# A change to a kernel

A Trainium2 kernel in raw Bass. Each change is traced through the code before it is run; then its result is given, and at the end why.

## The inputs

From the reference program:

~~~python
kernel_name = 'mk_adj_resnorm_d4_adj_r2_2fde83'
~~~

The reference program's inputs, by name, type and shape:

~~~text
x: float32 [16, 512, 128]
adj: float32 [512, 512]
L0_gnn_weight: float32 [128, 128]
L0_gnn_bias: float32 [128]
L1_gnn_w3_w: float32 [128, 256]
L1_gnn_w3_b: float32 [128]
L1_gnn_u3_w: float32 [128, 128]
L1_gnn_u3_b: float32 [128]
L1_gnn_w4_w: float32 [128, 256]
L1_gnn_w4_b: float32 [128]
L1_gnn_w5_w: float32 [128, 256]
L1_gnn_w5_b: float32 [128]
L1_gnn_u5_w: float32 [128, 128]
L1_gnn_u5_b: float32 [128]
L2_gnn_W: float32 [128, 128]
L2_gnn_b: float32 [128]
L3_gnn_W: float32 [2, 128, 128]
L3_gnn_e: float32 [1, 128]
L3_gnn_bias: float32 [128]
~~~

## The kernel

This version passes the check below. Parts that the changes do not touch are left out, as marked.

~~~python
from contextlib import ExitStack
import concourse.bass as bass
from concourse import mybir
P = 128
B, N, D = 16, 512, 128
T = N // P
STEPS = 5
EPS_NORM, EPS_LN = 1e-12, 1e-5
NEG = -9000000000000000.0
LOWEST = -3.0e38
COUNT_CAP = 200.0
F32 = mybir.dt.float32
F32R = mybir.dt.float32r
BF16 = mybir.dt.bfloat16
I32 = mybir.dt.int32
ALU = mybir.AluOpType
ACT = mybir.ActivationFunctionType
L0, L2, L3 = 0, STEPS + 1, STEPS + 2
UNITS = B * (STEPS + 3)
LAST = B * STEPS
BLOCK = 32
BLOCKS = P // BLOCK
AFTER = B * (STEPS + 1)
SWAPPED_TO = LAST + 11
SWAPPED = [*range(B, SWAPPED_TO), *range(AFTER, AFTER + B)]
LAGS = {"turn": (0, 0, 0, 0), "add": (2, 1, None, None), "stats": (2, 1, 1, 1), "norm": (4, 3, 2, 2), "split": (5, 4, 12, None),
        "cross": (5, None, 10, None), "back": (6, None, 13, None)}
RING = 8
LAST_PROMPT = 10
IN_STEP = 10
SLOTS = UNITS + 1 + LAGS["norm"][3] + 1
def stage(u):
    return u // B
def is_step(u):
    return B <= u < AFTER
def is_inner(u):
    return B <= u < LAST
def turn_lag(u):
    if stage(u) == L0:
        return 2
    if not is_step(u):
        return 1
    k = u - LAST
    return 5 if u < SWAPPED_TO else 4 + k // 4 if k <= IN_STEP else k - 5
def lag(what, u):
    if what == "add" and B - 2 <= u < B:
        return 1
    if stage(u) == L0 and what in ("stats", "norm", "split", "cross", "back"):
        return LAGS[what][0] + max(0, u - LAST_PROMPT)
    if LAST <= u < SWAPPED_TO and what in ("stats", "norm", "split"):
        return LAGS[what][1] + 1
    return LAGS[what][0 if stage(u) == L0 else 1 if is_step(u) else stage(u) - L2 + 2]
NORMED = sorted((u for u in range(UNITS) if not is_inner(u)), key=lambda u: (u + turn_lag(u) + lag("stats", u), -u))
ADDED = [*range(B - 3), B - 2, B - 3, B - 1]
SPLIT = sorted((u for u in NORMED if stage(u) != L3), key=lambda u: u + turn_lag(u) + lag("split", u))
def norms_at(s, what):
    return [u for u in NORMED if lag(what, u) is not None and u + turn_lag(u) + lag(what, u) == s]
def by_dve(n):
    return T // 2 if n <= LAST_PROMPT or is_step(n) and n - LAST >= IN_STEP - 2 else 0
SHARED = [u for u in NORMED if by_dve(u)]
EPS_BY_DVE = [u for u in NORMED if LAST + IN_STEP - 2 <= u < UNITS - B or u >= UNITS - 2]
HALVES = (slice(0, T // 2), slice(T // 2, T))
ADJ_AT = 9
BEFORE_AT = 2
OWNER_AT = 4
WEIGHTS_AT = 13
CHOSEN_AT = [B + 10 + 3 * k for k in range(T)]
LATE_AT = [at + 2 for at in CHOSEN_AT]
VALUE_AT = [at + 2 for at in CHOSEN_AT]
SUM_AT = VALUE_AT[-1] + 4
WHOLE_AT = SUM_AT + T + 1
L2_AT = WHOLE_AT + T + 3
assert L2_AT + T <= 4 * B
DIAG_AT = LAST
DIAG_EXP_AT = AFTER + 3
EXP_AT = AFTER + 5
INV_AT = EXP_AT + T
MIX_AT = EXP_AT + T + 1
assert MIX_AT + T <= UNITS - B
DOWN_AT = 1 + LAGS["cross"][2]
OUT_AT = 1 + LAGS["norm"][3]
def turns_at(s):
    found = []
    if s == ADJ_AT:
        found.append(("adj", 0))
    if MIX_AT <= s < MIX_AT + T:
        found.append(("mix", s - MIX_AT))
    found += [("back", u) for u in norms_at(s, "cross") if stage(u) == L0]
    if s == BEFORE_AT:
        found.append(("before", 0))
    if s == OWNER_AT:
        found.append(("owner", 0))
    if WEIGHTS_AT <= s < WEIGHTS_AT + 2:
        found.append(("weights", s - WEIGHTS_AT))
    if s in CHOSEN_AT:
        found.append(("chosen", CHOSEN_AT.index(s)))
    if s in VALUE_AT:
        found.append(("value", VALUE_AT.index(s)))
    found += [("result", u) for u in norms_at(s, "turn") if SWAPPED_TO <= u < AFTER]
    return found
TURNS = [x for s in range(SLOTS) for x in turns_at(s)]
TURN_NO = {x: i for i, x in enumerate(TURNS)}
SWAP_LAG = 6
Z_BEHIND = 0
def swaps(u):
    return sum(v <= u and v % 2 == u % 2 for v in SWAPPED)
def swap_lag(u):
    return 3 if is_step(u) else DOWN_AT
def read_by_act(turn):
    return turn[0] == "back"
def reads(k):
    return sum(read_by_act(x) == read_by_act(TURNS[k]) for x in TURNS[:k + 1])
def split_by_dve(u):
    return sum(not LAST <= v < SWAPPED_TO for v in SPLIT[:nth(SPLIT, u)])
def nth(order, u):
    return order.index(u) + 1
def flat(v):
    return v.rearrange("p a n -> p (a n)")
def graph_layers(nc, x, adj, w0, b0, w3, b3, u3, ub3, w4, b4, w5, b5, u5, ub5, w2, b2, wl3, e, bl3, mix_dram, d_dram, swap_dram, out):
    with ExitStack() as ctx:
        def sb(name, shape, dt=F32):
            return ctx.enter_context(nc.sbuf_tensor(name, shape, dt))
        def sem(name):
            return ctx.enter_context(nc.semaphore(name))
        def bank(name):
            return ctx.enter_context(nc.psum_tensor(name, [P, N], F32))
        res = sb("res", [P, B, T, D])
        nat_hi = sb("nat_hi", [P, B, T, D], F32R)
        nat_lo = sb("nat_lo", [P, B, T, D], F32R)
        feat = sb("feat", [P, B, N])
        adj_hi = sb("adj_hi", [P, T, N], F32R)
        adj_lo = sb("adj_lo", [P, T, N], F32R)
        with nc.sbuf_tensor("mix", [P, T, N], F32) as mix:
            pass
        eye_hi = sb("eye_hi", [P, T, N], F32R)
        with nc.sbuf_tensor("chosen", [P, T, N], F32R) as chosen:
            pass
        with ExitStack() as again:
            _, d_cols = (again.enter_context(nc.sbuf_tensor(n, [P, w], F32)) for n, w in (("above_d_cols", (T - 1) * N), ("d_cols", N)))
        eye_lo = sb("eye_lo", [P, T, N], F32R)
        later = sb("later", [P, T, N])
        with nc.sbuf_tensor("rows", [P, T, N], F32) as rows:
            pass
        with nc.sbuf_tensor("share_rows", [P, 2, N], F32) as share_rows:
            pass
        feat_hi, feat_lo, reset_hi, reset_lo = (sb(n, [P, N], F32R) for n in ("feat_hi", "feat_lo", "reset_hi", "reset_lo"))
        agg_hi = sb("agg_hi", [P, 2, N], F32R)
        with nc.sbuf_tensor("agg_all", [P, 2, N], F32) as agg_all:
            pass
        agg_lo = sb("agg_lo", [P, 2, N], F32R)
        gate_r = sb("gate_r", [P, 2, N])
        gate_z = sb("gate_z", [P, 2, N])
        cand = sb("cand", [P, 2, N])
        W_R, W_ZR, W_H, U_GATE, U_CAND = range(5)
        w_hi = sb("w_hi", [P, 5, D], F32R)
        w_lo = sb("w_lo", [P, 5, D], F32R)
        W_L0, W_L2, W_L3, W_SELF = range(4)
        with ExitStack() as again:
            _, owner_hi, owner_lo = (again.enter_context(nc.sbuf_tensor(n, [P, w * P], t))
# ... lines 160 to 167 left out
        B_R, B_Z, B_H = range(3)
# ... lines 169 to 178 left out
        row_sum, row_max, exp_sum, diag, lowest = (sb(n, [P, T]) for n in
                                                          ("row_sum", "row_max", "exp_sum", "diag", "lowest"))
        d_block, d_turned = sb("d_block", [P, BLOCK]), sb("d_turned", [P, BLOCK])
        row_d = d_block[:, 0:T]
        shares = d_block[:, 2 * T:4 * T].rearrange("p (a t) -> p a t", a=2)
        SHARE_DIAG, SHARE_REST = range(2)
        before, upto = (gate_r[:, 1, i:i + 1] for i in range(2))
        kcol_int = gate_r[:, 1, 4:5].bitcast(I32)
        kcol, e_col = sb("kcol", [P, 1]), sb("e_col", [P, 1])
        ranks = flat(later[:, :, :]).bitcast(BF16)
        count, mask = ranks[:, 0:T * N], ranks[:, T * N:2 * T * N]
        late = mask
        kk_int = feat[:, 12, 0:P].bitcast(I32)
        kk = feat[:, 12, P:2 * P]
        owner = feat[:, 13, 0:P]
        tri = feat[:, 14, 0:P // 2].bitcast(BF16)
        raw = flat(gate_z[:, :, :])
        RAW_W3, RAW_W4, RAW_W5, RAW_U3, RAW_U5 = 0, 2 * D, 4 * D, 6 * D, 7 * D
        raw2 = cand[:, 0, 2 * D:3 * D]
# ... lines 198 to 226 left out
        x_hi_made, x_lo_made = sem("x_hi_made"), sem("x_lo_made")
        agg_done, agg_hi_made, agg_lo_made = sem("agg_done"), sem("agg_hi_made"), sem("agg_lo_made")
        gate_done = sem("gate_done")
        z_done, cand_done = sem("z_done"), sem("cand_done")
        feat_hi_made, feat_lo_made = sem("feat_hi_made"), sem("feat_lo_made")
        r_made = sem("r_made")
        reset_made, reset_hi_made, reset_lo_made = sem("reset_made"), sem("reset_hi_made"), sem("reset_lo_made")
        z_made, cand_made = sem("z_made"), sem("cand_made")
        diff_made, move_made, state_made = sem("diff_made"), sem("move_made"), sem("state_made")
        turned = sem("turned")
        weighed = sem("weighed")
        result_made, result_lo_made = sem("result_made"), sem("result_lo_made")
        swapped, swap_hi_made, swap_lo_made = sem("swapped"), sem("swap_hi_made"), sem("swap_lo_made")
        swap_out, swap_in = ([sem(f"{n}{i}") for i in range(2)] for n in ("swap_out", "swap_in"))
        turn_read, turn_read_act, rows_read = sem("turn_read"), sem("turn_read_act"), sem("rows_read")
        squared, length_made, shift_made = sem("squared"), sem("length_made"), sem("shift_made")
        seeded, bias_seeded, bits_set = sem("seeded"), sem("bias_seeded"), sem("bits_set")
        half_done, eps_added, last_normed = sem("half_done"), sem("eps_added"), sem("last_normed")
        mean_negated = sem("mean_negated")
        statted, aggregated = sem("statted"), sem("aggregated")
        rstd_made = sem("rstd_made")
        normed, normed_act = sem("normed"), sem("normed_act")
        split_hi_made, split_lo_made = sem("split_hi_made"), sem("split_lo_made")
        l2_hi_made, mix_hi_made = sem("l2_hi_made"), sem("mix_hi_made")
        def sums(n):
            return res[:, n % B, :, :] if n < AFTER else layer_ps[n % 4][:, :].rearrange("p (t d) -> p t d", t=T)
        def last_sums():
            one, two = layer_ps[(UNITS - 1) % 4], agg_ps[UNITS % 2]
            return [ps[:, :].rearrange("p (t d) -> p t d", t=T)[:, part, :] for ps, part in zip((one, two), HALVES)]
        def wait_normed(eng, u):
            if by_dve(u):
                eng.wait_ge(normed, nth(SHARED, u))
            if by_dve(u) < T:
                eng.wait_ge(normed_act, nth(NORMED, u))
        block = ctx.enter_context(nc.Block())
        @block.sync
        def _(sp):
            def col(v):
                return v.rearrange("(d o) -> d o", o=1)
            def row(v):
                return v.rearrange("(o d) -> o d", o=1)
            def load_x(b):
                sp.dma_start(res[:, b, :, :], x[b].rearrange("(p t) d -> p t d", t=T)).then_inc(x_in[b], 16)
            for t in range(T):
                if t == T // 2:
# ... lines 272 to 282 left out
            sp.dma_start(raw2, w2).then_inc(param_in, 16)
            for b, at in ((b2, C_L2), (bl3, C_L3)):
                sp.dma_start(bias_rows[:, at, :], row(b).to_broadcast([P, D])).then_inc(param_in, 16)
            for i, v in enumerate((b3, b4, b5, ub3, ub5)):
                sp.dma_start(bias_raw[:, i:i + 1], col(v)).then_inc(param_in, 16)
            sp.dma_start(e_col[:, :], e.rearrange("o k -> k o")).then_inc(param_in, 16)
            sp.dma_start(e_last[:, :], e[0:1, P - 1:P].to_broadcast([P, 1])).then_inc(param_in, 16)
            for b in range(5, B):
                load_x(b)
            sp.wait_ge(eye_lo_made, T)
            sp.dma_start(adj_hi[:, :, :].bitcast(F32), eye_hi[:, :, :].bitcast(F32)).then_inc(adj_copied, 16)
            sp.dma_start(adj_lo[:, :, :].bitcast(F32), eye_lo[:, :, :].bitcast(F32)).then_inc(adj_copied, 16)
            cells = mix_dram.rearrange("n m -> (n m)")[0:N * N:N + 1].rearrange("(p t) -> p t", t=T)
            def swap(u):
                sp.wait_ge(swapped, nth(SWAPPED, u))
                sp.dma_start(swap_dram[u % B], cand[:, u % 2, :]).then_inc(swap_out[u % 2], 16)
            def swap_back(u):
                sp.wait_ge(swap_out[u % 2], 16 * swaps(u))
                if swaps(u) > 1:
                    sp.wait_ge(swap_in[u % 2], 16 * BLOCKS * (swaps(u) - 1))
                if u >= AFTER:
                    if u - B >= SWAPPED_TO:
                        sp.wait_ge(turn_read, reads(TURN_NO["result", u - B]))
                blocks = swap_dram[u % B].rearrange("(a i) (k q d) -> a q i k d", a=BLOCKS, q=BLOCKS, k=T)
                for j in range(BLOCKS):
                    part = slice(j * BLOCK, (j + 1) * BLOCK)
                    if u < AFTER:
                        to = nat_lo[part, u % B, :, :].rearrange("i k (a d) -> i k a d", a=BLOCKS).bitcast(F32)
                        sp.dma_start(to, blocks[:, j].rearrange("a i k d -> i k a d")).then_inc(swap_in[u % 2], 16)
                    else:
                        to = feat[part, u % B, :].rearrange("d (k q i) -> d k q i", k=T, q=BLOCKS)
                        rows_of = swap_dram[u % B].rearrange("(q d) (k a i) -> a d k q i", q=BLOCKS, k=T, a=BLOCKS)
                        sp.dma_start(to, rows_of[j]).then_inc(swap_in[u % 2], 16)
            def slot(s):
                for u in SWAPPED:
                    if u + swap_lag(u) == s:
                        swap(u)
                for u in SWAPPED:
                    if u + swap_lag(u) + 1 == s:
                        swap_back(u)
                if s - 1 in VALUE_AT:
                    k = VALUE_AT.index(s - 1)
                    sp.wait_ge(max_made, k + 1)
                    sp.dma_start(mix_dram.rearrange("(p t) m -> p t m", t=T)[:, k, :], mix[:, k, :]).then_inc(mix_stored, 16)
                k = s - LATE_AT[-1] - 1
                if 0 <= k < T:
                    sp.wait_ge(late_added, T)
                    if k:
                        sp.wait_ge(rows_again, 16 * k)
                    sp.dma_start(later[:, k, :], adj.rearrange("(p t) m -> t p m", t=T)[k]).then_inc(rows_again, 16)
                if s == LATE_AT[-1] + 1:
                    sp.dma_start(w_all[:, W_SELF, :], wl3[0]).then_inc(last_in, 16)
                    sp.dma_start(w_all[:, W_L3, :], wl3[1]).then_inc(last_in, 16)
                if s == SUM_AT + 2:
                    sp.wait_ge(const_made, consts)
                    sp.wait_ge(mix_stored, 16 * T)
                    sp.dma_start(diag[:, :], cells, allow_slow_non_contiguous=True).then_inc(diag_in, 16)
                if s == WHOLE_AT + 1:
                    sp.wait_ge(d_block_turned, 1)
                    for a in range(BLOCKS):
                        sp.dma_start(d_dram[0].rearrange("(t a i) -> a t i", a=BLOCKS, i=BLOCK)[a],
                                     d_turned[a * BLOCK:a * BLOCK + T, :]).then_inc(d_stored, 16)
                if s == WHOLE_AT + 3:
                    sp.wait_ge(d_stored, 16 * BLOCKS)
                    sp.wait_ge(turned, TURN_NO["value", T - 1] + 1)
                    sp.dma_start(d_cols[:, :], d_dram[0:1, :].to_broadcast([P, N])).then_inc(d_cols_in, 16)
                if s == L2_AT:
                    sp.wait_ge(diag_in, 16)
                    sp.dma_start(cells, lowest[:, :], allow_slow_non_contiguous=True).then_inc(diag_cut, 16)
                k = s - L2_AT - T
                if 0 <= k < T:
                    sp.wait_ge(diag_cut, 16)
                    sp.wait_ge(l2_lo_made, T)
                    sp.dma_start(later[:, k, :], mix_dram.rearrange("(p t) m -> t p m", t=T)[k]).then_inc(mix_loaded, 16)
                if s == INV_AT + 1:
                    sp.wait_ge(mix_loaded, 16 * T)
                    sp.wait_ge(d_block_turned, 2)
                    for a in range(BLOCKS):
                        sp.dma_start(mix_dram[0:2].rearrange("r (t a i) -> a (r t) i", a=BLOCKS, i=BLOCK)[a],
                                     d_turned[a * BLOCK + 2 * T:a * BLOCK + 4 * T, :]).then_inc(shares_stored, 16)
                if s == INV_AT + 3:
                    sp.wait_ge(shares_stored, 16 * BLOCKS)
                    sp.wait_ge(gate_done, AFTER)
                    sp.wait_ge(cand_done, AFTER - B)
                    sp.dma_start(share_rows[:, :, :], mix_dram[0:2, :].rearrange("(o a) n -> o a n", o=1)
                                 .to_broadcast([P, 2, N])).then_inc(share_rows_in, 16)
                u = s - OUT_AT
                if UNITS - B <= u < UNITS - 1:
                    wait_normed(sp, u)
                    sp.dma_start(out[u % B].rearrange("(p t) d -> p t d", t=T), res[:, u % B, :, :]).then_inc(stored, 16)
            for s in range(SLOTS):
                slot(s)
            sp.wait_ge(last_normed, 1)
            sp.dma_start(out[B - 1].rearrange("(p t) d -> p t d", t=T), res[:, B - 1, :, :]).then_inc(stored, 16)
            sp.wait_ge(stored, 16 * B)
        PARAMS = 15 * 16
        @block.scalar
        def _(act):
            act.wait_ge(const_made, consts)
            act.activation(exp_sum[:, 0:1], neg[:, :], ACT.Sigmoid)
            for t in range(T):
                if t == 1:
                    act.wait_ge(x_in[0], 16)
                    act.activation(nat_hi[:, 0, :, :], res[:, 0, :, :], ACT.Copy).then_inc(x_hi_made, 1)
                act.wait_ge(eye_turned, t + 1)
                act.activation(eye_hi[:, :, t * P:(t + 1) * P], prep_ps[t][:, :].rearrange("p (k i) -> p k i", k=T),
                               ACT.Copy).then_inc(eye_hi_made, 1)
            for b in range(1, 3):
                act.wait_ge(x_in[b], 16)
                act.activation(nat_hi[:, b, :, :], res[:, b, :, :], ACT.Copy).then_inc(x_hi_made, 1)
            def norm(n, first, end):
                i = NORMED.index(n)
                act.wait_ge(rstd_made, i + 1)
                act.wait_ge(shift_made, i + 1)
                summed = sums(n)
                for t in range(first, end):
                    last = act.activation(res[:, n % B, t, :], summed[:, t, :], ACT.Identity,
                                          scale=rstd[:, i % RING, t:t + 1], bias=shift[:, i % RING, t:t + 1])
                if end == T:
                    last.then_inc(normed_act, 1)
            def slot(s):
                u = s - 2
                if is_step(u):
                    act.wait_ge(z_done, u - B + 1)
                    if u >= B + 2:
                        act.wait_ge(move_made, u - B - 1)
                    act.activation(gate_z[:, u % 2, :], gate_ps[u % 2][:, :], ACT.Sigmoid,
                                   bias=bias[:, B_Z:B_Z + 1]).then_inc(z_made, 1)
                for n in norms_at(s, "split"):
                    if stage(n) != L3:
                        wait_normed(act, n)
                        act.activation(nat_hi[:, n % B, :, :], res[:, n % B, :, :], ACT.Copy).then_inc(split_hi_made, 1)
                for n in norms_at(s, "back"):
                    if stage(n) == L0:
                        k = TURN_NO["back", n]
                        act.wait_ge(turned, k + 1)
                        act.activation(feat[:, n, :], turn_ps[k % 2][:, :], ACT.Copy).then_inc(turn_read_act, 1)
                for n in norms_at(s, "norm"):
                    if stage(n) == L0:
                        norm(n, by_dve(n), T)
                if s < UNITS - B:
                    act.wait_ge(agg_done, s + 1)
                    if s >= 2:
                        act.wait_ge(gate_done, s - 1)
                    act.activation((agg_hi if is_step(s) else agg_all)[:, s % 2, :], agg_ps[s % 2][:, :],
                                   ACT.Copy).then_inc(agg_hi_made, 1)
                k = s - MIX_AT
                if 0 <= k < T:
                    n = TURN_NO["mix", k]
                    act.wait_ge(turned, n + 1)
                    act.wait_ge(agg_done, AFTER)
                    act.activation(adj_hi[:, k, :], turn_ps[n % 2][:, :], ACT.Copy).then_inc(mix_hi_made, 1)
                if s == DIAG_EXP_AT:
# ... lines 436 to 438 left out
                if is_step(u):
                    act.wait_ge(cand_done, u - B + 1)
                    if u - 2 in SWAPPED:
                        act.wait_ge(swap_out[u % 2], 16 * swaps(u - 2))
                    elif u >= B + 2:
                        act.wait_ge(state_made, u - B - 1)
                    act.activation(cand[:, u % 2, :], cand_ps[u % 2][:, :], ACT.Tanh,
                                   bias=bias[:, B_H:B_H + 1]).then_inc(cand_made, 1)
                u = s - 1
                if is_step(u):
                    act.wait_ge(gate_done, u + 1)
                    if is_step(u - 2):
                        act.wait_ge(reset_lo_made, u - 2 - B + 1)
                    act.activation(gate_r[:, u % 2, :], gate_ps[u % 2][:, :], ACT.Sigmoid,
                                   bias=bias[:, B_R:B_R + 1]).then_inc(r_made, 1)
                if is_step(s):
                    if s == B:
                        act.wait_ge(turned, TURN_NO["adj", 0] + 1)
                    if s > B:
                        act.wait_ge(gate_done, s)
                    act.wait_ge(turn_read_act, min(s - B + 1, B) if s < 2 * B else B)
                    if s >= 2 * B:
                        act.wait_ge(state_made, s - 2 * B + 1)
                    act.activation(feat_hi[:, :], feat[:, s % B, :], ACT.Copy).then_inc(feat_hi_made, 1)
                for n in norms_at(s, "norm"):
                    if by_dve(n) == 0 and B <= n < UNITS - 1:
                        norm(n, 0, T // 2)
                u = s - 1
                if is_step(u):
                    act.wait_ge(reset_made, u - B + 1)
                    if u > B:
                        act.wait_ge(cand_done, u - B)
                    act.activation(reset_hi[:, :], gate_r[:, u % 2, :], ACT.Copy).then_inc(reset_hi_made, 1)
                u = s - SWAP_LAG
                if is_inner(u):
                    act.wait_ge(swap_in[u % 2], 16 * BLOCKS * swaps(u))
                    act.activation(flat(nat_hi[:, u % B, :, :]), flat(nat_lo[:, u % B, :, :]).bitcast(F32),
                                   ACT.Copy).then_inc(swap_hi_made, 1)
                for n in norms_at(s, "norm"):
                    if stage(n) != L0 and n < UNITS - 1:
                        norm(n, T // 2, T)
                for n in norms_at(s, "turn"):
                    if stage(n) == L0:
                        act.wait_ge(gate_done, n + 1)
                        for t in range(T):
                            act.activation(feat[:, n, t * D:(t + 1) * D], layer_ps[n % 4][:, t * D:(t + 1) * D], ACT.Square,
                                           accum_out=length[:, n % 4, t:t + 1]).then_inc(squared, 1)
                if s < B:
# ... lines 487 to 493 left out
                if s + 3 < B:
                    act.wait_ge(x_in[s + 3], 16)
                    act.activation(nat_hi[:, s + 3, :, :], res[:, s + 3, :, :], ACT.Copy).then_inc(x_hi_made, 1)
                if s == ADJ_AT:
                    n = TURN_NO["adj", 0]
# ... lines 499 to 515 left out
                if 0 <= k < 2:
                    n = TURN_NO["weights", k]
                    act.wait_ge(turned, n + 1)
                    w = slice(W_R, W_H + 1) if k == 0 else slice(U_GATE, U_CAND + 1)
                    cols = 3 * D if k == 0 else 2 * D
                    if k == 0:
                        act.activation(w_all[:, W_L2, :], turn_ps[n % 2][:, cols:cols + D], ACT.Copy)
# ... lines 523 to 538 left out
        def _(pool):
            steps = [0]
            def link(ins):
                steps[0] += 1
                ins.then_inc(chain_pool, 1)
                pool.wait_ge(chain_pool, steps[0])
# ... lines 545 to 558 left out
            def slot(s):
                u = s - SWAP_LAG - 1
                if is_inner(u):
                    pool.wait_ge(swap_hi_made, u - B + 1)
                    pool.wait_ge(agg_hi_made, s + 1)
                    pool.tensor_tensor(flat(nat_lo[:, u % B, :, :]), flat(nat_lo[:, u % B, :, :]).bitcast(F32),
                                       flat(nat_hi[:, u % B, :, :]).bitcast(F32), ALU.subtract).then_inc(swap_lo_made, 1)
                for n in norms_at(s - 1, "split"):
                    if LAST <= n < SWAPPED_TO:
# ... lines 568 to 570 left out
                        pool.tensor_tensor(flat(nat_lo[:, n % B, :, :]), flat(res[:, n % B, :, :]),
                                           flat(nat_hi[:, n % B, :, :]).bitcast(F32), ALU.subtract).then_inc(result_lo_made, 1)
                for n in norms_at(s, "add"):
                    if LAST <= n < SWAPPED_TO:
                        pool.wait_ge(swap_in[n % 2], 16 * BLOCKS * swaps(n))
                        pool.wait_ge(agg_hi_made, s + 1)
                        pool.tensor_tensor(res[:, n % B, :, :], nat_lo[:, n % B, :, :].bitcast(F32), res[:, n % B, :, :],
                                           ALU.add).then_inc(result_made, 1)
                for n in norms_at(s, "back"):
                    if stage(n) == L2:
                        pool.wait_ge(share_rows_in, 16)
                        pool.wait_ge(swap_in[n % 2], 16 * BLOCKS * swaps(n))
                        if s < UNITS:
                            pool.wait_ge(agg_done, s + 1)
                        pool.tensor_tensor(feat[:, n % B, :], feat[:, n % B, :], share_rows[:, SHARE_DIAG, :],
                                           ALU.mult).then_inc(weighed, 1)
# ... lines 587 to 600 left out
                for n in behind + [n for n in norms_at(s, "stats") if not LAST <= n < SWAPPED_TO]:
# ... lines 602 to 618 left out
                    pool.wait_ge(rstd_made, i + 1)
                    pool.tensor_tensor(back, back, rstd[:, i % RING, :], ALU.mult).then_inc(shift_made, 1)
                if s == SUM_AT + T:
                    pool.wait_ge(row_sum_made, T)
# ... lines 623 to 631 left out
        def _(dve):
            steps = [0]
            def link(ins):
                steps[0] += 1
                ins.then_inc(chain_dve, 1)
                dve.wait_ge(chain_dve, steps[0])
            def last_norm(i):
                mean, var = (mean_var[:, i % RING, :, j:j + 1] for j in range(2))
                for h, (ps, part) in enumerate(zip(last_sums(), HALVES)):
                    if h == 0:
                        dve.wait_ge(gate_done, UNITS)
                    else:
                        dve.wait_ge(half_done, 1)
                    for t in range(part.start, part.stop):
# ... lines 646 to 653 left out
                for ps, part in zip(last_sums(), HALVES):
                    link(dve.tensor_tensor(res[:, B - 1, part, :], ps, mean[:, part, :].to_broadcast([P, T // 2, D]),
                                           ALU.subtract))
                dve.wait_ge(rstd_made, i + 1)
                dve.tensor_tensor(res[:, B - 1, :, :], res[:, B - 1, :, :],
                                  rstd[:, i % RING, :, None].to_broadcast([P, T, D]), ALU.mult).then_inc(last_normed, 1)
            def x_lo(b):
                dve.wait_ge(x_hi_made, b + 1)
                dve.tensor_tensor(nat_lo[:, b, :, :], res[:, b, :, :], nat_hi[:, b, :, :].bitcast(F32),
                                  ALU.subtract).then_inc(x_lo_made, 1)
            dve.memset(zeros[:, :].bitcast(F32), 0.0).then_inc(zeros_made, 1)
            def mask_rows(t):
                dve.wait_ge(adj_in[t], 16)
                dve.tensor_scalar(mask[:, t * N:(t + 1) * N], rows[:, t, :], 0.0, None, ALU.is_gt).then_inc(mask_made, 1)
# ... lines 668 to 670 left out
                if t == 1:
                    x_lo(0)
                dve.wait_ge(eye_hi_made, t + 1)
                cols = slice(t * P, (t + 1) * P)
                dve.tensor_tensor(eye_lo[:, :, cols], prep_ps[t][:, :].rearrange("p (k i) -> p k i", k=T),
                                  eye_hi[:, :, cols].bitcast(F32), ALU.subtract).then_inc(eye_lo_made, 1)
            x_lo(1)
            x_lo(2)
            mask_rows(2)
            mask_rows(3)
            def slot(s):
                def turn_of(*key):
                    dve.wait_ge(turned, TURN_NO[key] + 1)
                    return turn_ps[TURN_NO[key] % 2]
                for n in norms_at(s, "cross"):
                    if stage(n) == L2:
                        wait_normed(dve, n)
                        if n - 2 >= AFTER:
                            dve.wait_ge(swap_out[n % 2], 16 * swaps(n - 2))
                        dve.transpose(cand[:, n % 2, :], flat(res[:, n % B, :, :])).then_inc(swapped, 1)
                if s == BEFORE_AT + 1:
                    link(dve.tensor_copy(kk, kk_int))
                    link(dve.tensor_copy(kcol[:, :], kcol_int[:, :]))
                    dve.tensor_copy(before[:, :], turn_of("before", 0)[:, 0:1]).then_inc(turn_read, 1)
                    dve.wait_ge(turn_read, reads(TURN_NO["before", 0]))
                    link(dve.tensor_tensor(upto[:, :], before[:, :], count[:, T * N - 1:T * N], ALU.add))
                    link(dve.tensor_scalar(owner, kk, before[:, 0:1], None, ALU.is_gt))
                    link(dve.scalar_tensor_tensor(out=owner, in0=kk, scalar=upto[:, 0:1], in1=owner,
                                                  op0=ALU.is_le, op1=ALU.mult))
                    dve.tensor_copy(owner_b[:, :], owner).then_inc(owner_made, 1)
                    dve.tensor_scalar(count, count, before[:, 0:1], None, ALU.add).then_inc(count_made, 1)
# ... lines 702 to 705 left out
                    dve.wait_ge(param_in, PARAMS)
                    link(dve.tensor_scalar(owner_hi[:, :], ps, e_col[:, 0:1], None, ALU.mult))
                    dve.scalar_tensor_tensor(out=owner_lo[:, :], in0=ps, scalar=e_col[:, 0:1],
                                             in1=owner_hi[:, :].bitcast(F32), op0=ALU.mult,
                                             op1=ALU.subtract).then_inc(turn_read, 1)
                k = s - WEIGHTS_AT - 1
                if 0 <= k < 2:
                    ps = turn_of("weights", k)
                    w = slice(W_R, W_H + 1) if k == 0 else slice(U_GATE, U_CAND + 1)
                    cols = 3 * D if k == 0 else 2 * D
                    dve.wait_ge(w_hi_made, k + 1)
                    dve.tensor_tensor(w_lo[:, w, :], ps[:, 0:cols].rearrange("p (a d) -> p a d", d=D),
                                      w_hi[:, w, :].bitcast(F32), ALU.subtract).then_inc(turn_read, 1)
                if s - 1 in CHOSEN_AT:
                    k = CHOSEN_AT.index(s - 1)
                    dve.tensor_scalar(chosen[:, k, :], turn_of("chosen", k)[:, :], kcol[:, 0:1], None,
                                      ALU.is_equal).then_inc(turn_read, 1)
                if s - 1 in VALUE_AT:
                    k = VALUE_AT.index(s - 1)
                    dve.wait_ge(late_added, k + 1)
                    dve.tensor_tensor_reduce(out=mix[:, k, :], in0=mix[:, k, :], in1=turn_of("value", k)[:, :],
                                             scale=1.0, scalar=LOWEST, op0=ALU.add, op1=ALU.max,
                                             accum_out=row_max[:, k:k + 1]).then_inc(turn_read, 1)
                    dve.wait_ge(turn_read, reads(TURN_NO["value", k]))
                    dve.tensor_scalar(row_max[:, k:k + 1], row_max[:, k:k + 1], -1.0, None, ALU.mult).then_inc(max_made, 1)
                for n in sorted((n for n in norms_at(s, "add") if stage(n) == L0 or n >= SWAPPED_TO), key=lambda n: stage(n) == L0 and n < B - 2):
                    b = n % B
                    if stage(n) == L0:
                        dve.wait_ge(length_made, n + 1)
                        for t in range(T):
                            last = dve.scalar_tensor_tensor(
                                out=res[:, b, t, :], in0=layer_ps[n % 4][:, t * D:(t + 1) * D],
                                scalar=length[:, n % 4, t:t + 1], in1=res[:, b, t, :], op0=ALU.mult, op1=ALU.add)
                        last.then_inc(rows_read, 1)
                    else:
                        dve.tensor_tensor(res[:, b, :, :], turn_of("result", n)[:, :].rearrange("p (t d) -> p t d", t=T),
                                          res[:, b, :, :], ALU.add).then_inc(turn_read, 1)
                if AFTER <= s < UNITS:
                    wait_normed(dve, s - B)
                    if s < AFTER + 2:
                        dve.wait_ge(z_made, s - 2 - B + 1)
                    elif s < AFTER + 4:
                        dve.wait_ge(cand_made, s - 4 - B + 1)
                    else:
                        wait_normed(dve, s - 4)
                    if s == AFTER:
                        dve.wait_ge(param_in, PARAMS)
                    c = C_L2 if stage(s) == L2 else C_L3
                    if s == UNITS - 1:
                        dve.wait_ge(agg_hi_made, s)
                        for ps, part in zip(last_sums(), HALVES):
                            last = dve.tensor_tensor(ps, res[:, B - 1, part, :],
                                                     bias_rows[:, c:c + 1, :].to_broadcast([P, T // 2, D]), ALU.add)
                        last.then_inc(seeded, 1)
                    else:
                        dve.tensor_tensor(sums(s), res[:, s % B, :, :], bias_rows[:, c:c + 1, :].to_broadcast([P, T, D]),
                                          ALU.add).then_inc(seeded, 1)
                for n in norms_at(s, "norm"):
                    if by_dve(n):
                        i = NORMED.index(n)
                        dve.wait_ge(rstd_made, i + 1)
                        for t in range(by_dve(n)):
                            last = dve.tensor_scalar(res[:, n % B, t, :], sums(n)[:, t, :],
                                                     mean_var[:, i % RING, t, 0:1], rstd[:, i % RING, t:t + 1],
                                                     ALU.subtract, ALU.mult)
# ... lines 771 to 776 left out
                if is_step(u) and u in SWAPPED:
                    dve.wait_ge(state_made, u - B + 1)
                    dve.transpose(cand[:, u % 2, :], feat[:, u % B, :]).then_inc(swapped, 1)
                u = s - 2
                if is_step(u):
                    dve.wait_ge(cand_made, u - B + 1)
                    dve.tensor_tensor(cand[:, u % 2, :], cand[:, u % 2, :], feat[:, u % B, :],
                                      ALU.subtract).then_inc(diff_made, 1)
                u = s - 1
                if is_step(u):
                    dve.wait_ge(r_made, u - B + 1)
                    dve.tensor_tensor(gate_r[:, u % 2, :], gate_r[:, u % 2, :], feat[:, u % B, :],
                                      ALU.mult).then_inc(reset_made, 1)
                u = s - 2
# ... lines 791 to 853 left out
                if s == 0:
                    dve.wait_ge(const_made, consts)
                    dve.wait_ge(mask_made, T)
                    dve.tensor_tensor_scan(count, mask, cap[:, 0:1].to_broadcast([P, T * N]), 0.0, ALU.add,
                                           ALU.min).then_inc(counted, 1)
                if s in LATE_AT:
                    k = LATE_AT.index(s)
# ... lines 861 to 898 left out
                if UNITS - B <= s < UNITS:
                    if s == UNITS - B:
                        dve.wait_ge(agg_hi_made, s)
                        dve.wait_ge(share_rows_in, 16)
                    dve.wait_ge(agg_done, s + 1)
                    dve.wait_ge(gate_done, s - 1)
                    dve.tensor_tensor(agg_all[:, s % 2, :], agg_ps[s % 2][:, :], share_rows[:, SHARE_REST, :],
# ... lines 906 to 909 left out
        def _(pe):
# ... lines 911 to 915 left out
            pe.wait_ge(ident_made, 1)
            def turn_rows(to, m, k):
                for t in range(T):
                    last = pe.transpose(to[:, t * P:(t + 1) * P], m[:, t, k:k + T * (P - 1) + 1:T], ident[:, :])
                return last
            def turn_chunk(t):
                pe.wait_ge(adj_in[t], 16)
                for k in range(T):
                    block = prep_ps[t][:, k * P:(k + 1) * P]
                    last = pe.transpose(block, rows[:, t, k:k + T * (P - 1) + 1:T], ident[:, :])
                    if k == t:
                        last = pe.matmul(block, ident[:, :], ident[:, :], start=False, stop=True,
                                         skip_group_check=True)
                last.then_inc(eye_turned, 1)
            def first_sums(half, part):
                cols = slice(half * (N // 2), (half + 1) * (N // 2))
                x, m = (nat_lo if part == 1 else nat_hi), (eye_lo if part == 2 else eye_hi)
                for k in range(T):
                    last = pe.matmul(agg_ps[0][:, cols], x[:, 0, k, :], m[:, k, cols], start=part == 0 and k == 0,
                                     stop=part == 2 and k == T - 1)
                return last
# ... lines 937 to 950 left out
            pe.wait_ge(eye_lo_made, T)
            first_sums(1, 2).then_inc(agg_done, 1)
            def product(ps, w, hi, lo, start, stop, lo_made=None, count=0):
                pe.matmul(ps, w_hi[:, w, :], hi, start=start, stop=False, skip_group_check=True)
                pe.matmul(ps, w_lo[:, w, :], hi, start=False, stop=False, skip_group_check=True)
                if lo_made is not None:
                    pe.wait_ge(lo_made, count)
                return pe.matmul(ps, w_hi[:, w, :], lo, start=False, stop=stop, skip_group_check=True)
            def by_rows(ps, m, w, stop):
                for t in range(T):
                    last = pe.matmul(ps[:, t * P:(t + 1) * P], m[:, t * P:(t + 1) * P], w_all[:, w, :], start=False,
                                     stop=stop, skip_group_check=True)
                return last
# ... lines 964 to 995 left out
            def candidate(u):
                if u >= B + 2:
                    pe.wait_ge(cand_made, u - 2 - B + 1)
                else:
                    pe.wait_ge(rows_read, nth(ADDED, u - 2))
                product(cand_ps[u % 2][:, :], W_H, agg_hi[:, u % 2, :], agg_lo[:, u % 2, :], True, False)
            def update_gate(u):
                pe.wait_ge(r_made, u - B + 1)
                product(gate_ps[u % 2][:, :], W_ZR, agg_hi[:, u % 2, :], agg_lo[:, u % 2, :], False,
                        True).then_inc(z_done, 1)
            def slot(s):
                if 0 < s < UNITS:
# ... lines 1008 to 1025 left out
                    for k in range(T):
# ... lines 1027 to 1031 left out
                        if k == Z_BEHIND and is_step(s - 2):
                            update_gate(s - 2)
                    last.then_inc(agg_done, 1)
                u = s - 2
                if is_step(u):
# ... lines 1037 to 1057 left out
                for kind, i in turns_at(s):
                    k = TURN_NO[kind, i]
                    to = turn_ps[k % 2]
                    if k >= 2:
                        if read_by_act(TURNS[k - 2]):
                            pe.wait_ge(turn_read_act, reads(k - 2))
                        if k - 1 > sum(map(read_by_act, TURNS[:k - 1])):
                            pe.wait_ge(turn_read, sum(not read_by_act(x) for x in TURNS[:k - 1]))
# ... lines 1066 to 1106 left out
_INS = ['x', 'adj', 'L0_gnn_weight', 'L0_gnn_bias', 'L1_gnn_w3_w', 'L1_gnn_w3_b', 'L1_gnn_u3_w', 'L1_gnn_u3_b',
        'L1_gnn_w4_w', 'L1_gnn_w4_b', 'L1_gnn_w5_w', 'L1_gnn_w5_b', 'L1_gnn_u5_w', 'L1_gnn_u5_b', 'L2_gnn_W',
        'L2_gnn_b', 'L3_gnn_W', 'L3_gnn_e', 'L3_gnn_bias']
def kernel(**inputs):
# ... lines 1111 to 1115 left out
    for name in _INS:
        a = np.ascontiguousarray(inputs[name])
        arrays[f"in_{name}"] = a
        args.append(nc.dram_tensor(f"in_{name}", a.shape, mybir.dt.from_np(a.dtype), kind="ExternalInput").ap())
    args.append(nc.dram_tensor("mix_rows", (N, N), F32, kind="Internal").ap())
    args.append(nc.dram_tensor("d_cols_row", (1, N), F32, kind="Internal").ap())
    args.append(nc.dram_tensor("state_blocks", (B, P, N), F32, kind="Internal").ap())
    args.append(nc.dram_tensor("out", (B, N, D), F32, kind="ExternalOutput").ap())
# ... lines 1124 to 1127 left out
~~~

## The check

Each version is built for the chip and then run in the instruction-level simulator with its race detector on. The run must end, and the outputs must be finite and agree with the reference within bounds. A version can fail by a data race, a semaphore race, a deadlock, NaN or inf, wrong values, a read of memory that it has not written, or a refusal by the build. The simulator fills memory that was never written with NaN and refuses most reads of bytes that still belong to an earlier tile.

## Change 1, to the kernel above

~~~diff
--- before.py
+++ after.py
@@ -27,6 +27,7 @@
         "cross": (5, None, 10, None), "back": (6, None, 13, None)}
 RING = 8
 LAST_PROMPT = 10
+BACK_FROM = LAST_PROMPT + 1
 IN_STEP = 10
 SLOTS = UNITS + 1 + LAGS["norm"][3] + 1
 def stage(u):
@@ -85,7 +86,7 @@
         found.append(("adj", 0))
     if MIX_AT <= s < MIX_AT + T:
         found.append(("mix", s - MIX_AT))
-    found += [("back", u) for u in norms_at(s, "cross") if stage(u) == L0]
+    found += [("back", u) for u in norms_at(s, "cross") if u < BACK_FROM]
     if s == BEFORE_AT:
         found.append(("before", 0))
     if s == OWNER_AT:
@@ -137,6 +138,8 @@
             pass
         with ExitStack() as again:
             _, d_cols = (again.enter_context(nc.sbuf_tensor(n, [P, w], F32)) for n, w in (("above_d_cols", (T - 1) * N), ("d_cols", N)))
+        with nc.sbuf_tensor("staged", [P, 2, N], F32) as staged:
+            pass
         eye_lo = sb("eye_lo", [P, T, N], F32R)
         later = sb("later", [P, T, N])
         with nc.sbuf_tensor("rows", [P, T, N], F32) as rows:
@@ -239,6 +242,7 @@
         swapped, swap_hi_made, swap_lo_made = sem("swapped"), sem("swap_hi_made"), sem("swap_lo_made")
         swap_out, swap_in = ([sem(f"{n}{i}") for i in range(2)] for n in ("swap_out", "swap_in"))
         turn_read, turn_read_act, rows_read = sem("turn_read"), sem("turn_read_act"), sem("rows_read")
+        back_swapped, back_out, back_in = sem("back_swapped"), sem("back_out"), sem("back_in")
         squared, length_made, shift_made = sem("squared"), sem("length_made"), sem("shift_made")
         seeded, bias_seeded, bits_set = sem("seeded"), sem("bias_seeded"), sem("bits_set")
         half_done, eps_added, last_normed = sem("half_done"), sem("eps_added"), sem("last_normed")
@@ -295,6 +299,8 @@
             cells = mix_dram.rearrange("n m -> (n m)")[0:N * N:N + 1].rearrange("(p t) -> p t", t=T)
             def swap(u):
                 sp.wait_ge(swapped, nth(SWAPPED, u))
+                if B + BACK_FROM <= u < 2 * B:
+                    sp.wait_ge(back_in, 16 * BLOCKS * (u - B - BACK_FROM + 1))
                 sp.dma_start(swap_dram[u % B], cand[:, u % 2, :]).then_inc(swap_out[u % 2], 16)
             def swap_back(u):
                 sp.wait_ge(swap_out[u % 2], 16 * swaps(u))
@@ -313,10 +319,27 @@
                         to = feat[part, u % B, :].rearrange("d (k q i) -> d k q i", k=T, q=BLOCKS)
                         rows_of = swap_dram[u % B].rearrange("(q d) (k a i) -> a d k q i", q=BLOCKS, k=T, a=BLOCKS)
                         sp.dma_start(to, rows_of[j]).then_inc(swap_in[u % 2], 16)
+            def back(n):
+                sp.wait_ge(back_swapped, n - BACK_FROM + 1)
+                sp.dma_start(swap_dram[n], staged[:, n % 2, :]).then_inc(back_out, 16)
+            def back_to_rows(n):
+                sp.wait_ge(back_out, 16 * (n - BACK_FROM + 1))
+                if n > BACK_FROM:
+                    sp.wait_ge(back_in, 16 * BLOCKS * (n - BACK_FROM))
+                rows_of = swap_dram[n].rearrange("(q d) (k a i) -> a d k q i", q=BLOCKS, k=T, a=BLOCKS)
+                for j in range(BLOCKS):
+                    to = feat[j * BLOCK:(j + 1) * BLOCK, n, :].rearrange("d (k q i) -> d k q i", k=T, q=BLOCKS)
+                    sp.dma_start(to, rows_of[j]).then_inc(back_in, 16)
             def slot(s):
                 for u in SWAPPED:
                     if u + swap_lag(u) == s:
                         swap(u)
+                for n in norms_at(s, "cross"):
+                    if BACK_FROM <= n < B:
+                        back(n)
+                for n in norms_at(s - 1, "cross"):
+                    if BACK_FROM <= n < B:
+                        back_to_rows(n)
                 for u in SWAPPED:
                     if u + swap_lag(u) + 1 == s:
                         swap_back(u)
@@ -413,7 +436,7 @@
                         wait_normed(act, n)
                         act.activation(nat_hi[:, n % B, :, :], res[:, n % B, :, :], ACT.Copy).then_inc(split_hi_made, 1)
                 for n in norms_at(s, "back"):
-                    if stage(n) == L0:
+                    if n < BACK_FROM:
                         k = TURN_NO["back", n]
                         act.wait_ge(turned, k + 1)
                         act.activation(feat[:, n, :], turn_ps[k % 2][:, :], ACT.Copy).then_inc(turn_read_act, 1)
@@ -456,7 +479,10 @@
                         act.wait_ge(turned, TURN_NO["adj", 0] + 1)
                     if s > B:
                         act.wait_ge(gate_done, s)
-                    act.wait_ge(turn_read_act, min(s - B + 1, B) if s < 2 * B else B)
+                    if s < B + BACK_FROM:
+                        act.wait_ge(turn_read_act, s - B + 1)
+                    elif s < 2 * B:
+                        act.wait_ge(back_in, 16 * BLOCKS * (s - B - BACK_FROM + 1))
                     if s >= 2 * B:
                         act.wait_ge(state_made, s - 2 * B + 1)
                     act.activation(feat_hi[:, :], feat[:, s % B, :], ACT.Copy).then_inc(feat_hi_made, 1)
@@ -683,6 +709,13 @@
                     dve.wait_ge(turned, TURN_NO[key] + 1)
                     return turn_ps[TURN_NO[key] % 2]
                 for n in norms_at(s, "cross"):
+                    if BACK_FROM <= n < B:
+                        wait_normed(dve, n)
+                        if n >= BACK_FROM + 2:
+                            dve.wait_ge(back_out, 16 * (n - BACK_FROM - 1))
+                        if n == BACK_FROM:
+                            dve.wait_ge(agg_done, B)
+                        dve.transpose(staged[:, n % 2, :], flat(res[:, n, :, :])).then_inc(back_swapped, 1)
                     if stage(n) == L2:
                         wait_normed(dve, n)
                         if n - 2 >= AFTER:
~~~

### Trace

1. The diff, hunk by hunk.
 - `BACK_FROM = 11`.
 - `turns_at`: the "back" turns of n = 11..15 leave `TURNS`, so later turns change index and, from value 0 on, `turn_ps` parity.
 - `staged` [P, 2, N] F32 is allocated and freed just before `eye_lo`, so it overlays existing bytes.
 - New semaphores `back_swapped`, `back_out`, `back_in`.
 - SP `swap(u)` waits on `back_in` for u = 27..31.
 - SP gains `back(n)` (staged to `swap_dram[n]`) and `back_to_rows(n)` (four DMAs into `feat[:, n, :]`), called in slots.
 - ACT copies only n < 11 from `turn_ps`.
 - ACT `feat_hi` waits on `turn_read_act` for s < 27, and on `back_in` for s = 27..31.
 - DVE gains a transpose of `res[:, n]` into `staged[:, n % 2, :]`.

2. Slot numbers. The L0 cross lag is 5 + max(0, n-10) and the turn lag is 2. So cross falls at 19, 21, 23, 25, 27 for n = 11..15. The norm slots are 18, 20, 22, 24, 26. `back(n)` is issued in the cross slot and `back_to_rows(n)` one slot later: 20, 22, 24, 26, 28. `feat_hi` reads feat 11..15 at s = 27..31, so the data is produced before its use in program terms.

3. Turns. Are the PSUM turn waits still right with five entries gone? Indices come from `TURN_NO`, and PE waits are computed from `TURNS`. chosen 0 (slot 26) now has back 9 two places before it, so it waits on `turn_read_act`. value 0 (slot 28) has back 10 two before, and waits on `turn_read_act` too. chosen 1 has chosen 0 two before and waits on `turn_read`. The waits follow the list, and the DVE reader uses the same parity expression. The unprinted PE turn bodies cannot be checked. No fault here.

4. Layout. DVE transposes 32×32 blocks: `staged[q*32+d, k*128+a*32+i]` = `res[q*32+i, k, a*32+d]`. `rows_of[j]` delivers index [d, k, q, i] of that, written to `feat[j*32+d, k*128+q*32+i]` with a = j. That is `res[p, k, D]` at feat[D, k*128+p], exactly what the PE transposes per t gave. The DMA's partition is dim 0 on the SBUF side and the later dims stay in the row, so the form is legal. Values are right.

5. Semaphore counts. `back_out`: `back_to_rows(13)` waits 48 at slot 24, before `back(14)` is issued at 25, so stores never overlap on this semaphore. `back_in`: `back_to_rows(n)` waits 64*(n-11) before adding its own 64, so a threshold identifies one n. `swap(27)` waits 64 (n = 11 read back), and `swap(31)` waits 320. ACT at s = 27 waits 64, at s = 31 waits 320. `swap_dram[11..15]` is therefore not overwritten before it is read back. No semaphore is met by a wrong mixture.

6. Deadlock? At slot 19 DVE needs normed 11 (ACT slot 18) and `agg_done` 16 (PE slot 15). SP slot 19 waits `back_swapped` 1. At slot 23 DVE waits `back_out` 16, issued in SP slot 19. At slot 27 ACT waits on a transfer issued in SP slot 20. Every edge points backwards, so there is no cycle.

7. `feat[:, 11..15]` writers. ACT uses feat[:, n, :] as the Square output at slot n+2, and kk, owner and tri live in feat 12..14 around slots 0..3. The Square chain runs through `squared`, `length_made`, the residual add, stats and norm before `wait_normed(dve, n)` and `back_swapped`. The incoming DMA is behind it. Readers on DVE (`reset`, `diff`) come after `r_made` and `cand_made`, which follow ACT's `back_in` wait. Closed.

8. Where is `staged`? `chosen` is allocated and freed after `eye_hi`, and so is `staged`, with `eye_lo` next. All three start at the same byte. `staged[:, 0, :]` covers `eye_lo[:, 0, :]` and `chosen[:, 0, :]`; `staged[:, 1, :]` covers index 1. `d_cols` is the fourth quarter and is untouched. No space is added.

9. First write of `staged` against the earlier life as `eye_lo`. PE reads `eye_lo` for layer 0, and `dve.wait_ge(agg_done, B)` covers units 0..15. The DMA `adj_lo <- eye_lo` also reads it. Does anything order that before DVE slot 19? DVE slot 17 waits `r_made` 1, which needs `gate_done` 17, after the unit-16 aggregation. That unit should use the adjacency copy; its operand lines and the `adj_copied` wait are left out. Nothing printed speaks against it.

10. Reuse within `staged`. n = 13 (half 1) waits `back_out` 16, the store of 11. n = 14 (half 0) waits 32, the store of 12. n = 15 (half 1) waits 48, the store of 13. Correct, and each wait covers only the store two back. The stores of 14 and 15 are waited for by no later `staged` write.

11. Who next writes those bytes? `CHOSEN_AT` = [26, 29, 32, 35]. DVE at slot 27 runs `dve.tensor_scalar(chosen[:, k, :], ...)` with k = 0, writing the bytes of `staged[:, 0, :]`. The last reader there is `back(14)`: `sp.dma_start(swap_dram[n], staged[:, n % 2, :])`, issued in SP slot 25, signalling `back_out` 64. Before the chosen write DVE has waited only for `back_out` 48 (n = 15, same slot). Is 64 reached transitively?

12. Routes. The only wait for 64 is SP's in `back_to_rows(14)`, slot 26. SP work issued after that: four `back_in` DMAs of n = 14 (ACT waits for 256 at slot 30), `swap_back(22)` (ACT waits at slot 28, since SWAP_LAG is 6), and `swap(24)` in slot 27 (ACT tanh waits at slot 28). The chosen write depends on PE's chosen turn in slot 26 and on ACT results of slot 26 at latest. ACT slot 26 waits `swap_in` of u = 20 and `swap_out` of u = 22, both issued no later than SP slot 25's leading `swap(22)`, ahead of `back(14)`. No printed route leads from `back_out` 64 to DVE slot 27.

13. Could queue order stand in? The Trainium skill's DMA page says that, within one queue of one SDMA engine, a later descriptor's completion shows earlier reads are done. That would need DVE to have observed a DMA issued after `back(14)`. The first ones, `swap_back(21)` and `swap(23)`, are observed by ACT only in slot 27, and DVE takes ACT's slot-27 tanh result, `cand_made` for u = 25, after its chosen write. The page names the completion semaphore as the usable ordering, and it is missing here.

14. The second half is similar. chosen 1 is written at DVE slot 30 over `staged[:, 1, :]`, last read by `back(15)`, issued in slot 27. The wait for 80 is in SP slot 28. SP work behind it is `swap_back(24)`, awaited by ACT in slot 30, and slot 29's `swap(26)`, also awaited in slot 30. ACT slot 29 sees at latest `swap(25)`, issued before that wait. Again no semaphore edge precedes the write.

15. Weighing. Arithmetic, counts, DRAM reuse and the feat path all hold. The overlay protects its start with `agg_done` but not its end against `chosen`. The DVE write of `chosen[:, 0, :]` is unordered with the SP DMA still entitled to read `staged[:, 0, :]`. A real run would likely have finished the read by then, but the race detector goes by ordering. The forecast is a data race in SBUF, met first at DVE slot 27.

Verdict before the run: it fails with a data race (chance of passing: 14 in 100).

### Result

The version failed with a data race.

~~~text
RaceCondition: Single-core race (core 0)
WRITE(chosen) without proper synchronization with prior op READ(staged) that updates back_out to 64, but this WRITE only waited on back_out >= 48. The prior op is SDMA packets on HWDGE queue of SP (qSPDynamicHW) engines 0,1,2,3,4,5,6,7,8,9,10,11,12,13,14,15 (#81 on engine 0).
Prior Instruction I-158 :  SP DMACopy wait:S[back_swapped]>=4 out=[dt.float32@state_blocks_set+917504:[[512, 128], [1, 512]]] in=[dt.float32@staged_set:[[1024, 128], [1, 512]]] queue=qSPDynamicHW mode=Copy oob_is_err=True cce_op=AluOpType.bypass single_packet=False ant_dge_precooked=True  update:S[back_out]+=16
Current Instruction I-4797 : DVE TensorScalarPtr wait:S[turned]>=17 out=[dt.float32r@chosen_set:[[2048, 128], [1, 512]]] in=[dt.float32@turn_ps0_set:[[512, 128], [1, 512]], dt.float32@kcol_set:[[1, 128], [1, 1]]] op0=AluOpType.is_equal reverse0=False op1=AluOpType.bypass reverse1=False apply_transpose=False is_tensor_scalar_addr=False is_scalar_tensor_tensor=False is_tensor_tensor_scan=False negate_second_output=False  update:S[turn_read]++1
~~~

## Trying a fix

Steps 11 and 12 found it: the WRITE is `chosen[:, 0, :]` in DVE slot 27, the READ is `back(14)`, fourth store, `back_out` 64; DVE's 48 is the third store. Step 14's slip at `chosen[:, 1, :]` needs 80. Waits of 64 and 80 belong before those writes.

~~~diff
--- before.py
+++ after.py
@@ -752,4 +752,6 @@
                 if s - 1 in CHOSEN_AT:
                     k = CHOSEN_AT.index(s - 1)
+                    if k < 2:
+                        dve.wait_ge(back_out, 16 * (B - BACK_FROM - 1 + k))
                     dve.tensor_scalar(chosen[:, k, :], turn_of("chosen", k)[:, :], kcol[:, 0:1], None,
                                       ALU.is_equal).then_inc(turn_read, 1)
~~~

The waits are 64 for k = 0 and 80 for k = 1, the last store of each half. SP waits for 64 in slot 26 before it issues `back(15)`, so the fifth increment cannot stand in for the fourth. The stores are issued in SP slots 25 and 27 from earlier DVE transposes, so no cycle appears. Quarters 2 and 3 never held `staged`. The remaining risk is a hidden fault in the later `feat` or `swap_dram` path or in left-out lines. Chance of passing: 88 in 100.

The patched version passed the check.

The passing run confirms that no race was left in the simulator with the waits for 64 and 80 in place; the patched version was not run on a chip. The patch cures the fault and keeps the change whole. It gives up the freedom of DVE to write `chosen` 0 while store 14 is in flight. The try is wrong that a wait for 80 has to be added: the printed code already orders `chosen` 1 after the reads of store 15. SP issues `swap(25)` in slot 28, behind `back(15)` of slot 27, with the same shape and so on the same 16 rings, and within one ring a later packet's write comes after an earlier packet's read. ACT waits for `swap(25)` before its tanh of u = 27 in slot 29, and DVE takes that result through `cand_made` in slot 29, before the `chosen` 1 write in slot 30. No version with the wait for 64 alone was run.

## Why change 1 failed

The rule that decides the case is from the Trainium skill's DMA page: only the full completion count shows that a DMA is finished, so the engine that next writes the source bytes has to be ordered after that count, directly or through another engine, or after the completion of a later DMA on every ring that the first one used, since a later packet's write in a ring comes after an earlier packet's read. Before the change no `staged` store read these bytes in the slots around the `chosen` writes, so those writes needed no such wait.

On a chip a late SP queue could store `chosen` bytes as state 14, so harm is possible there; not run.

The trace in hindsight. Steps 11 and 12 decided it: store 14 in slot 25, a wait for 48, the overwrite in slot 27. The slot numbers come from the code, not from the message. Step 14 is wrong to call the second half similar: it names `swap(25)` but looks only for a wait on 80, and does not ask, as step 13 did for the first half, whether queue order stands in. For `chosen` 1 it does, since DVE has seen `swap(25)` complete in slot 29. Steps 3 and 9 leaned on left-out PE lines; the run of the patched version, which keeps the changed turn list, the `agg_done` wait and `staged` over indices 0 and 1 of `eye_lo`, raised no objection there in the simulator.

To carry over. When a staging buffer is laid over bytes that a later tensor reuses, check that the next writer is ordered after the last DMA reads of it, by their full count or by a later DMA on all the same rings. Waits made for double-buffer reuse stop two stores short.
